# A change to a kernel

A Trainium2 kernel in raw Bass. Each change is traced through the code before it is run; then its result is given, and at the end why.

## The kernel

This version passes the check below. Parts that the changes do not touch are left out, as marked.

~~~python
from contextlib import ExitStack
import concourse.bass as bass
from concourse import mybir
P = 128
F32 = mybir.dt.float32
BF16 = mybir.dt.bfloat16
I32 = mybir.dt.int32
U32 = mybir.dt.uint32
ALU = mybir.AluOpType
ACT = mybir.ActivationFunctionType
AX = mybir.AxisListType
LN_EPS = 1e-5
LOWEST = -3.0e38
def wait_from_first(eng, sem, count):
    if isinstance(count, int) and count <= 0:
        return
    eng.wait_ge(sem, count)
def tower_kernel(nc, ids, A, B, WqT, WkT, WvT, WoT, bqkv, bo, WrT, W1, b1T, W2, b2, out):
    RANK, E = B.shape
    NX, _, EW = W1.shape
    T = ids.shape[0] * ids.shape[1]
    NB, S = 2, T // 2
    NT = T // P
    H, D = 16, E // 16
    NH2 = E // P
    CH = 512
    TC = CH // P
    NC = T // CH
    QT = S // P
    SUB = 4
    MID = EW // (NH2 * SUB)
    MH = MID // P
    KO = E // SUB
    CAP = int(1.5 * T / NX)
    SCALE = 1.0 / float(D) ** 0.5
    G = CH // 8
    assert CAP == P and NB * NX <= P and NC % 2 == 0 and G == 64 and 8 * D == P and H == D
    h_dram = nc.dram_tensor("h_dram", [T, E], F32).ap()
    qkv_dram = nc.dram_tensor("qkv_dram", [NC, 3, E, CH], F32).ap()
    xn_dram = nc.dram_tensor("xn_dram", [T, E], F32).ap()
    ctx = ExitStack()
    with ctx:
        def sb(name, shape, dt=F32):
            return ctx.enter_context(nc.sbuf_tensor(name, shape, dt))
        def sem(name):
            return ctx.enter_context(nc.semaphore(name))
        big = sb("big", [P, 4 * P * G])
        q_bd = [big[:, n * P * G:(n + 1) * P * G].rearrange("p (m g) -> p m g", g=G) for n in (0, 1)]
        v_bd = [big[:, n * P * G:(n + 1) * P * G].rearrange("p (m g) -> p m g", g=G) for n in (2, 3)]
# ... lines 50 to 53 left out
        k_op = sb("k_op", [P, 2, H, G])
        y_t = sb("y_t", [P, NH2, NB, H, P])
        work = sb("work", [P, 5760])
        ident = sb("ident", [P, P])
        eps = sb("eps", [P, 1])
        pad = sb("pad", [P, 2])
        ids_sb = sb("ids_sb", [P, NT], I32)
        b_sb = sb("b_sb", [2 * RANK, E])
        bqkv_sb = sb("bqkv_sb", [P, 3 * NH2])
        bo_sb = sb("bo_sb", [P, E])
        wo_sb = sb("wo_sb", [P, NH2, E])
        wr_sb = sb("wr_sb", [P, NH2, NX])
        b1_sb = sb("b1_sb", [P, NX * SUB * MH])
        bn6 = sb("bn6", [P, 2, 6])
        mean_var = sb("mean_var", [P, 2, 2])
        std = sb("std", [P, 2])
        rstd = sb("rstd", [P, 2])
        rows_sb = sb("rows_sb", [P, 2 * TC, RANK])
        def carve(base, at, n):
            return base[:, at:at + n], at + n
        at = 0
        wqkv_sb, at = carve(work, at, 3 * NH2 * E)
        wqkv_sb = wqkv_sb.rearrange("p (w h e) -> p w h e", w=3, h=NH2)
        xnT, at = carve(work, at, 2 * NH2 * CH)
        xnT = xnT.rearrange("p (k h t) -> p k h t", k=2, h=NH2)
        rowsT, at = carve(work, at, P)
        h_sb, at = carve(work, at, 2 * E)
        h_sb = h_sb.rearrange("p (k e) -> p k e", k=2)
        xn, at = carve(work, at, 2 * E)
        xn = xn.rearrange("p (k e) -> p k e", k=2)
        prob = sb("prob", [P, G, H])
        prob_t = sb("prob_t", [P, G * H])
        row_max = sb("row_max", [P, G])
        row_sum = sb("row_sum", [P, G])
        qkv_sb, at = carve(work, at, 2 * CH)
# ... lines 89 to 104 stand in the diff
        y_flat = y_t[:, :, :, :, :].rearrange("p w b h r -> p (w b h r)")
        at = 0
        top, at = carve(y_flat, at, CAP)
        top_at, at = carve(y_flat, at, CAP)
        top_atf, at = carve(y_flat, at, CAP)
        topT, at = carve(y_flat, at, P)
        topiT, at = carve(y_flat, at, P)
        b2_sb, at = carve(y_flat, at, WB * E)
        b2_sb = b2_sb.rearrange("p (k e) -> p k e", k=WB)
        flip, at = carve(y_flat, at, P)
        first_row, at = carve(y_flat, at, P)
        ones, at = carve(y_flat, at, P)
        sel_mask, at = carve(y_flat, at, NX)
        sel_v, at = carve(y_flat, at, NX)
        sel_max, at = carve(y_flat, at, NX)
        sel_w, at = carve(y_flat, at, NX)
        sel_if, at = carve(y_flat, at, NX)
        sel_rden, at = carve(y_flat, at, NX)
        rev_if, at = carve(y_flat, at, NX)
        tok_idx, at = carve(y_flat, at, NX)
        tok_idx = tok_idx.bitcast(I32)
        at = 0
        xg, at = carve(work, at, 4 * E)
        xg = xg.rearrange("p (k e) -> p k e", k=4)
        xgT, at = carve(work, at, 2 * E)
        xgT = xgT.rearrange("p (k e) -> p k e", k=2)
        act, at = carve(work, at, 2 * SUB * MH * P)
        act = act.rearrange("p (k s t) -> p k s t", k=2, t=P)
        y_sb, at = carve(work, at, 4 * E)
        y_sb = y_sb.rearrange("p (k e) -> p k e", k=4)
        assert at <= 5760
        bank = [ctx.enter_context(nc.psum_tensor(f"bank{i}", [P, CH], F32)) for i in range(4)]
        sc_ps = ctx.enter_context(nc.psum_tensor("sc_ps", [P, 2, CH], F32))
        pt_ps = ctx.enter_context(nc.psum_tensor("pt_ps", [P, 2, CH], F32))
        s_const = sem("s_const")
        s_id = sem("s_id")
        s_zero = sem("s_zero")
        s_ids = sem("s_ids")
        s_w = sem("s_w")
        s_rows = [sem(f"s_rows{k}") for k in range(8)]
        s_rowsT = sem("s_rowsT")
# ... lines 146 to 152 stand in the diff
        s_rstd = sem("s_rstd")
        s_xn = sem("s_xn")
        s_xT = sem("s_xT")
        s_xT_sb = sem("s_xT_sb")
# ... lines 157 to 163 stand in the diff
        s_exp = sem("s_exp")
        s_sum = sem("s_sum")
# ... lines 166 to 168 left out
        s_pt_sb = sem("s_pt_sb")
        s_pv = sem("s_pv")
# ... lines 171 to 178 stand in the diff
        t_mv = sem("t_mv")
        t_std = sem("t_std")
        t_rstd = sem("t_rstd")
        t_xn = sem("t_xn")
        t_xn_st = [sem(f"t_xn_st{k}") for k in range(2)]
        t_xT = sem("t_xT")
        t_xT_sb = sem("t_xT_sb")
        t_lg = sem("t_lg")
        t_lg_sb = sem("t_lg_sb")
        c_fill = sem("c_fill")
        c_top = sem("c_top")
        c_T = sem("c_T")
        c_T_sb = sem("c_T_sb")
        c_rev = sem("c_rev")
# ... lines 193 to 203 left out
        e_y = sem("e_y")
        e_yb = sem("e_yb")
# ... lines 206 to 213 stand in the diff
            eng.dma_start(w_slot[s][:, EW:WN], W2[bass.ds(e, 1), :, :].rearrange("a p n -> (a p) n")).then_inc(e_w[s], 16)
        def embed_chunks(eng, step):
            for c in range(4):
                step(c, c % 2, True, c >= 1, c >= 2)
            with eng.Fori(2, NC // 2) as i:
                for u in range(2):
                    step(2 * i + u, u, True, True, True)
            step(NC, 0, False, True, True)
            step(NC + 1, 1, False, False, True)
        @block.sync
        def _(sp):
            sp.dma_start(ids_sb[:, :], ids).then_inc(s_ids, 16)
            for k in range(2):
                sp.dma_start(b_sb[k * RANK:(k + 1) * RANK, :], B).then_inc(s_w, 16)
            for n, w in enumerate((WqT, WkT, WvT)):
                sp.dma_start(wqkv_sb[:, n, :, :], w.rearrange("(h p) e -> p h e", p=P)).then_inc(s_w, 16)
            sp.dma_start(bqkv_sb[:, :], bqkv).then_inc(s_w, 16)
            sp.dma_start(wo_sb[:, :, :], WoT.rearrange("(h p) e -> p h e", p=P)).then_inc(s_w, 16)
            sp.dma_start(wr_sb[:, :, :], WrT.rearrange("(h p) e -> p h e", p=P)).then_inc(s_w, 16)
            sp.dma_start(bo_sb[:, :], bo.to_broadcast([P, E])).then_inc(s_w, 16)
# ... lines 234 to 299 stand in the diff
                new = sp.snap(e + WS)
                sp.wait_ge(e_y, e + 1)
# ... lines 302 to 314 left out
        def _(pool):
            pool.memset(ident[:, :], 0.0).then_inc(s_id, 1)
            pool.memset(eps[:, :], LN_EPS).then_inc(s_const, 1)
# ... lines 318 to 320 left out
            for n in range(2):
                pool.memset(v_bd[n][:, :, :], 0.0).then_inc(s_zero, 1)
            pool.wait_ge(s_ids, 16)
            for t in range(NT):
                k = t % (2 * TC)
                if t >= 2 * TC:
                    pool.wait_ge(s_rowsT, (t - 2 * TC) // 2 + 1)
                pool.indirect_dma_start(out=rows_sb[:, k, :], out_offset=None, in_=A,
# ... lines 329 to 346 stand in the diff
            pool.wait_ge(s_id, 3)
            pool.affine_select(out=flip[:, :], in_=flip[:, :], compare_op=ALU.not_equal, fill=1.0,
                               base=1 - P, pattern=[[1, P]], channel_multiplier=1).then_inc(s_const, 1)
            pool.affine_select(out=first_row[:, :], in_=first_row[:, :], compare_op=ALU.not_equal, fill=1.0,
# ... lines 351 to 358 stand in the diff
                pool.indirect_dma_start(out=xg[:, e % 4, :], out_offset=None, in_=xn_dram,
                                        in_offset=bass.IndirectOffsetOnAxis(ap=tok_idx[:, e:e + 1], axis=0)
                                        ).then_inc(e_xg[e % 4], 16)
            def add_out(e):
# ... lines 363 to 365 left out
                pool.indirect_dma_start(out=out, out_offset=bass.IndirectOffsetOnAxis(ap=tok_idx[:, e:e + 1], axis=0),
                                        in_=y_sb[:, e % 4, :], in_offset=None, compute_op=ALU.add).then_inc(e_out, 16)
# ... lines 368 to 370 left out
                if e >= 2:
                    add_out(e - 2)
        @block.tensor
# ... lines 374 to 400 stand in the diff
                    last = pe.matmul(bank[2 + n % 2][:, :], wqkv_sb[:, n // 2, h, f:f + P], xnT[:, cp, h, :],
# ... lines 402 to 486 stand in the diff
            pe.wait_ge(s_const, 5)
            pe.wait_ge(c_T_sb, 2)
            pe.matmul(bank[2][:, 0:NX], flip[:, :], topT[:, 64:64 + NX], start=True, stop=True)
            pe.matmul(bank[2][:, 64:64 + NX], flip[:, :], topiT[:, 64:64 + NX], start=True, stop=True)
            pe.matmul(bank[2][:, 128:128 + NX], first_row[:, :], topT[:, 0:NX], start=True, stop=True)
# ... lines 492 to 494 left out
            pe.matmul(bank[3][:, 0:NX], ones[:, :], sel_w[:, :], start=True, stop=True).then_inc(c_sum, 1)
# ... lines 496 to 515 left out
            def down(e, k, s):
# ... lines 517 to 523 left out
                last.then_inc(e_y, 1)
# ... lines 525 to 531 left out
            with pe.Fori(1, NX // WS) as i:
                for s in range(WS):
                    expert(WS * i + s, s, i + 1)
            down(NX - 1, 1, WS - 1)
# ... lines 536 to 554 stand in the diff
                sc.wait_ge(s_qkv, 6 * c + n + 1)
                if not (isinstance(c, int) and c == 0 and n < 2):
                    sc.wait_ge(s_qkv_st[k], 16 * (3 * c + n // 2))
                src, dst = bank[2 + k][:, :], qkv_sb[:, k, :]
                if n // 2 == 2:
                    src = src.rearrange("p (g u) -> p g u", u=8)
                    dst = dst.rearrange("p (u g) -> p g u", u=8)
                sc.activation(dst, src, ACT.Identity, bias=bqkv_sb[:, n:n + 1]).then_inc(s_qkv_sb, 1)
            def exponentials(c):
                sc.wait_ge(s_sub, c + 1)
                sc.activation(prob[:, :, :], prob[:, :, :], ACT.Exp, scale=SCALE).then_inc(s_exp, 1)
            def prob_t_copy(c):
                sc.wait_ge(s_pt, c + 1)
                wait_from_first(sc, s_pv, c)
# ... lines 569 to 624 stand in the diff
            h_bank = [sc_ps[:, 0, :], sc_ps[:, 1, :], pt_ps[:, 0, :], pt_ps[:, 1, :]]
            def gelus(e, k):
                for half in range(2):
                    sc.wait_ge(e_h, 2 * e + half + 1)
                    if half == 0:
                        wait_from_first(sc, e_y, e - 1)
                    for q in range(4):
                        n = 4 * half + q
                        last = sc.activation(act[:, k, n, :], h_bank[2 * k + half][:, q * P:(q + 1) * P], ACT.Gelu,
                                             bias=b1_sb[:, bass.ds(e * SUB * MH + n, 1)])
                    last.then_inc(e_act, 1)
            for e in range(2):
                gelus(e, e)
            with sc.Fori(1, NX // 2) as i:
                for k in range(2):
                    gelus(2 * i + k, k)
        @block.vector
# ... lines 642 to 667 stand in the diff
                dve.tensor_reduce(row_max[:, :], scores_v, axis=AX.X, op=ALU.max).then_inc(s_max, 1)
                dve.wait_ge(s_max, c + 1)
                wait_from_first(dve, s_pt, c)
                dve.tensor_tensor(prob[:, :, :], scores_v, row_max[:, :].unsqueeze(2).to_broadcast([P, G, H]),
                                  ALU.subtract).then_inc(s_sub, 1)
            def probabilities(c):
                dve.wait_ge(s_exp, c + 1)
                dve.tensor_reduce(row_sum[:, :], prob[:, :, :], axis=AX.X, op=ALU.add).then_inc(s_sum, 1)
                dve.wait_ge(s_sum, c + 1)
                dve.reciprocal(row_sum[:, :], row_sum[:, :]).then_inc(s_rsum, 1)
                dve.wait_ge(s_rsum, c + 1)
# ... lines 679 to 716 stand in the diff
            def link(ins):
# ... lines 718 to 722 left out
            for n in range(steps):
                eight = top[0:LP, 8 * n:8 * n + 8]
                dve.max(eight, logits[0:LP, :]).then_inc(c_max, 1)
                dve.wait_ge(c_max, n + 1)
                dve.max_index(top_u[0:LP, 8 * n:8 * n + 8], eight, logits[0:LP, :]).then_inc(c_rep, 1)
                dve.match_replace(logits[0:LP, :], eight, logits[0:LP, :], LOWEST).then_inc(c_rep, 1)
# ... lines 729 to 773 left out
def kernel(x, L0_tok_A, L0_tok_B, L0_attn_Wq, L0_attn_bq, L0_attn_Wk, L0_attn_bk, L0_attn_Wv, L0_attn_bv,
# ... lines 775 to 780 left out
    x, A, B = np.asarray(x), np.asarray(L0_tok_A), np.asarray(L0_tok_B)
    E = B.shape[1]
    W1, W2 = np.asarray(L0_ffn_W1), np.asarray(L0_ffn_W2)
    NX, SUB, _, MID = W1.shape
# ... lines 785 to 804 left out
~~~

## The check

Each version is built for the chip and then run in the instruction-level simulator with its race detector on. The run must end, and the outputs must be finite and agree with the reference within bounds. A version can fail by a data race, a semaphore race, a deadlock, NaN or inf, wrong values, a read of memory that it has not written, or a refusal by the build. The simulator fills memory that was never written with NaN and refuses most reads of bytes that still belong to an earlier tile. The race detector takes semaphore waits and drains, with what follows from them, as order. Queue order serves between TensorE's matmuls and transposes, except in the row-tile case below; on another engine it does not order a compute instruction's write after an earlier compute instruction's read, whatever the distance. It also counts as data races, when nothing orders them, two engines on one PSUM bank and 32-partition quadrant, reads included; two matmuls from different row tiles of one tiling mode into one bank and quadrant; and two Pool instructions in which different Q7 cores both read or both write the same 16 partitions, the cores being counted from each operand's start partition. A wait on an engine's compute instruction covers its earlier compute instructions. Most reads of SBUF or PSUM bytes last written under another tensor's name are refused, padding included.

## Change 1, to the kernel above

~~~diff
--- before.py
+++ after.py
@@ -89,16 +89,13 @@
         qkv_sb = qkv_sb.rearrange("p (k t) -> p k t", k=2)
         assert at <= 5760
         at = 0
-        res_sb, at = carve(work, at, 2 * E)
-        res_sb = res_sb.rearrange("p (k e) -> p k e", k=2)
-        h2_sb, at = carve(work, at, 2 * E)
-        h2_sb = h2_sb.rearrange("p (k e) -> p k e", k=2)
-        xn2, at = carve(work, at, 2 * E)
-        xn2 = xn2.rearrange("p (k e) -> p k e", k=2)
-        att_sb, at = carve(work, at, 2 * E)
-        att_sb = att_sb.rearrange("p (k h r) -> p k h r", k=2, h=NH2)
+        res_sb, at = carve(work, at, 4 * E)
+        h2_sb, at = carve(work, at, 4 * E)
+        xn2, at = carve(work, at, 4 * E)
+        res_sb, h2_sb, xn2 = (v.rearrange("p (k n e) -> p k n e", k=2, n=2) for v in (res_sb, h2_sb, xn2))
         xn2T, at = carve(work, at, 2 * E)
-        xn2T = xn2T.rearrange("p (k e) -> p k e", k=2)
+        xn2T = xn2T.rearrange("p (h t) -> p h t", h=NH2)
+        att_sb = prob[:, :, :].rearrange("p g h -> p (g h)").rearrange("p (k h n r) -> p k h n r", k=2, h=NH2, n=2)
         logits, at = carve(work, at, S)
         LP = 64 + NX
         assert at <= 5760
@@ -146,7 +143,7 @@
         s_rowsT_sb = sem("s_rowsT_sb")
         s_h = sem("s_h")
         s_h_sb = sem("s_h_sb")
-        s_h_st = [sem(f"s_h_st{k}") for k in range(2)]
+        s_h_st = sem("s_h_st")
         s_bn = sem("s_bn")
         s_mv = sem("s_mv")
         s_std = sem("s_std")
@@ -157,7 +154,8 @@
         s_qkv = sem("s_qkv")
         s_qkv_sb = sem("s_qkv_sb")
         s_qkv_st = [sem(f"s_qkv_st{k}") for k in range(2)]
-        s_ops = [sem(f"s_ops{k}") for k in range(2)]
+        s_qk = [sem(f"s_qk{k}") for k in range(2)]
+        s_v = [sem(f"s_v{k}") for k in range(2)]
         s_sc = sem("s_sc")
         s_max = sem("s_max")
         s_sub = sem("s_sub")
@@ -171,8 +169,8 @@
         s_y = sem("s_y")
         t_att = sem("t_att")
         t_res = [sem(f"t_res{k}") for k in range(2)]
+        t_res_b = sem("t_res_b")
         t_o = sem("t_o")
-        t_add = sem("t_add")
         t_h2 = sem("t_h2")
         t_h2_st = [sem(f"t_h2_st{k}") for k in range(2)]
         t_bn = sem("t_bn")
@@ -206,8 +204,6 @@
         e_y_sb = sem("e_y_sb")
         e_out = sem("e_out")
         block = ctx.enter_context(nc.Block())
-        PROJ = ((0,), (1, 2), (3, 4), (5,))
-        OPS = 16 * 24
         prob_f = prob[:, :, :].rearrange("p g h -> p (g h)")
         def load_weights(eng, e, s):
             eng.dma_start(w_slot[s][:, 0:EW], W1[bass.ds(e, 1), :, :].rearrange("a p n -> (a p) n")).then_inc(e_w[s], 16)
@@ -234,66 +230,77 @@
             sp.dma_start(b1_sb[:, :], b1T).then_inc(s_w, 16)
             h_rows = h_dram.rearrange("(c b t u) e -> c t b u e", b=8, t=8, u=8)
             def store_h(c, j):
-                k = j % 2
-                sp.wait_ge(s_h_sb, c * TC + j + 1)
-                for tt in range(2):
-                    if j == TC - 1 and tt == 1:
-                        wait_from_first(sp, s_pv, c - 2)
-                    sp.dma_start(h_rows[bass.ds(c, 1), 2 * j + tt, :, :, :].rearrange("c b u e -> (c b) u e"),
-                                 h_sb[G * tt:G * tt + G, k, :]).then_inc(s_h_st[k], 16)
+                sp.wait_ge(s_h_sb, 2 * c + j + 1)
+                for n in range(4):
+                    k, tt = n // 2, n % 2
+                    sp.dma_start(h_rows[bass.ds(c, 1), 4 * j + n, :, :, :].rearrange("c b u e -> (c b) u e"),
+                                 h_sb[G * tt:G * tt + G, k, :]).then_inc(s_h_st, 16)
             def store_qkv(c, n):
                 sp.wait_ge(s_qkv_sb, 6 * c + n + 1)
                 sp.dma_start(qkv_dram[bass.ds(c, 1), n // 2, (n % 2) * P:(n % 2) * P + P, :]
                              .rearrange("c f t -> (c f) t"), qkv_sb[:, n % 2, :]).then_inc(s_qkv_st[n % 2], 16)
-            def load_operands(c, cp):
+            def operand_source(c, w, t):
+                return qkv_dram[bass.ds(c, 1), w, :, G * t:G * t + G]
+            def load_qk(c, cp):
+                sp.wait_ge(s_qkv_st[0], 48 * c + 32)
+                sp.wait_ge(s_qkv_st[1], 48 * c + 32)
+                for t in range(8):
+                    r = slice(D * t, D * t + D)
+                    sp.dma_start(q_bd[cp][r, H * t:H * t + H, :],
+                                 operand_source(c, 0, t).rearrange("c (h d) g -> (c d) h g", d=D)).then_inc(s_qk[cp], 16)
+                    sp.dma_start(k_op[r, cp, :, :],
+                                 operand_source(c, 1, t).rearrange("c (h d) g -> (c d) h g", d=D)).then_inc(s_qk[cp], 16)
+            def load_v(c, cp):
                 sp.wait_ge(s_qkv_st[0], 48 * (c + 1))
                 sp.wait_ge(s_qkv_st[1], 48 * (c + 1))
                 for t in range(8):
-                    r = slice(D * t, D * t + D)
-                    src = [qkv_dram[bass.ds(c, 1), w, :, G * t:G * t + G] for w in range(3)]
-                    sp.dma_start(q_bd[cp][r, H * t:H * t + H, :], src[0].rearrange("c (h d) g -> (c d) h g", d=D)
-                                 ).then_inc(s_ops[cp], 16)
-                    sp.dma_start(k_op[r, cp, :, :], src[1].rearrange("c (h d) g -> (c d) h g", d=D)
-                                 ).then_inc(s_ops[cp], 16)
-                    sp.dma_start(v_bd[cp][r, D * t:D * t + D, :], src[2].rearrange("c (h d) g -> (c h) d g", d=D)
-                                 ).then_inc(s_ops[cp], 16)
+                    sp.dma_start(v_bd[cp][D * t:D * t + D, D * t:D * t + D, :],
+                                 operand_source(c, 2, t).rearrange("c (h d) g -> (c h) d g", d=D)).then_inc(s_v[cp], 16)
             def sp_step(c, cp, front, project, attend):
-                for j in range(TC):
-                    if front:
-                        store_h(c, j)
-                    if project:
-                        for n in PROJ[j]:
-                            store_qkv(c - 1, n)
+                if isinstance(c, int) and c == 1:
+                    sp.wait_ge(s_zero, 4)
+                if front:
+                    store_h(c, 0)
                 if project:
-                    if isinstance(c, int) and c == 1:
-                        sp.wait_ge(s_zero, 4)
-                    if not front:
-                        sp.wait_ge(s_pv, c - 2)
-                    load_operands(c - 1, 1 - cp)
+                    for n in range(4):
+                        store_qkv(c - 1, n)
+                    wait_from_first(sp, s_pv, c - 2)
+                    load_qk(c - 1, 1 - cp)
+                if front:
+                    store_h(c, 1)
+                if project:
+                    for n in range(4, 6):
+                        store_qkv(c - 1, n)
+                    load_v(c - 1, 1 - cp)
             embed_chunks(sp, sp_step)
             sp.wait_ge(s_pv, NC)
             for s in range(WS):
                 sp.dma_start(w_slot[s][:, 0:EW], W1[s, :, :]).then_inc(e_w[s], 16)
                 sp.dma_start(w_slot[s][:, EW:WN], W2[s, :, :]).then_inc(e_w[s], 16)
-            for k in range(2):
-                sp.wait_ge(s_h_st[k], 2 * 16 * NT // 2)
-            def load_res(t, k):
-                wait_from_first(sp, t_add, t - 1)
-                sp.dma_start(res_sb[:, k, :], h_dram[bass.ds(t * P, P), :]).then_inc(t_res[k], 16)
-            def store_tile(t, k):
-                sp.wait_ge(t_h2, t + 1)
-                sp.dma_start(out[bass.ds(t * P, P), :], h2_sb[:, k, :]).then_inc(t_h2_st[k], 16)
-                sp.wait_ge(t_xn, t + 1)
-                sp.dma_start(xn_dram[bass.ds(t * P, P), :], xn2[:, k, :]).then_inc(t_xn_st[k], 16)
+            sp.wait_ge(s_h_st, 64 * NT // 2)
+            def load_res(p, k):
+                wait_from_first(sp, t_h2, p - 1)
+                sp.dma_start(res_sb[:, k, :, :], h_dram[bass.ds(p * 2 * P, 2 * P), :].rearrange("(n p) e -> p n e", p=P)
+                             ).then_inc(t_res[k], 16)
+            def store_pair(p, k):
+                sp.wait_ge(t_h2, p + 1)
+                sp.dma_start(out[bass.ds(p * 2 * P, 2 * P), :].rearrange("(n p) e -> p n e", p=P), h2_sb[:, k, :, :]
+                             ).then_inc(t_h2_st[k], 16)
+                sp.wait_ge(t_xn, p + 1)
+                sp.dma_start(xn_dram[bass.ds(p * 2 * P, 2 * P), :].rearrange("(n p) e -> p n e", p=P), xn2[:, k, :, :]
+                             ).then_inc(t_xn_st[k], 16)
             load_res(0, 0)
             load_res(1, 1)
-            with sp.Fori(0, NT // 2 - 1) as i:
-                for k in range(2):
-                    store_tile(2 * i + k, k)
+            for k in range(2):
+                store_pair(k, k)
+                load_res(k + 2, k)
+            with sp.Fori(1, NT // 4 - 1) as i:
+                for k in range(2):
+                    store_pair(2 * i + k, k)
                     load_res(2 * i + k + 2, k)
             for k in range(2):
-                store_tile(NT - 2 + k, k)
-            sp.wait_ge(t_att, NT)
+                store_pair(NT // 2 - 2 + k, k)
+            sp.wait_ge(t_att, NT // 2)
             for e in range(WB):
                 sp.dma_start(b2_sb[:, e, :], b2[e:e + 1, :].to_broadcast([P, E])).then_inc(e_b2[e], 16)
             def refill(e, s):
@@ -329,18 +336,24 @@
                                         in_offset=bass.IndirectOffsetOnAxis(ap=ids_sb[:, t:t + 1], axis=0)
                                         ).then_inc(s_rows[k], 16)
             pool.wait_ge(s_y, 2 * NC)
-            def lay_tile(t, b, tt, k):
-                wait_from_first(pool, t_o, t - 1)
-                pool.tensor_copy(att_sb[:, k, :, :],
-                                 y_t[:, :, bass.ds(b, 1), bass.ds(tt, 1), :].rearrange("p h b t r -> p h (b t r)")
+            def lay_pair(p, b, pp, k):
+                wait_from_first(pool, t_o, p - 1)
+                pool.tensor_copy(att_sb[:, k, :, :, :].rearrange("p h n r -> p h (n r)"),
+                                 y_t[:, :, bass.ds(b, 1), bass.ds(2 * pp, 2), :].rearrange("p h b n r -> p h (b n r)")
                                  ).then_inc(t_att, 1)
-            lay_tile(0, 0, 0, 0)
-            lay_tile(1, 0, 1, 1)
-            with pool.Fori(1, NT // 2) as i:
-                for k in range(2):
-                    t = 2 * i + k
-                    lay_tile(t, t // QT, t % QT, k)
-            pool.wait_ge(t_att, NT)
+            def bias_pair(p, k):
+                pool.wait_ge(t_res[k], 16 * ((p - k) // 2 + 1))
+                pool.tensor_tensor(res_sb[:, k, :, :], res_sb[:, k, :, :], bo_sb[:, :].unsqueeze(1).to_broadcast([P, 2, E]),
+                                   ALU.add).then_inc(t_res_b, 1)
+            for k in range(2):
+                lay_pair(k, 0, k, k)
+                bias_pair(k, k)
+            with pool.Fori(1, NT // 4) as i:
+                for k in range(2):
+                    p = 2 * i + k
+                    lay_pair(p, p // (QT // 2), p % (QT // 2), k)
+                    bias_pair(p, k)
+            pool.wait_ge(t_att, NT // 2)
             pool.memset(flip[:, :], 0.0).then_inc(s_id, 1)
             pool.memset(first_row[:, :], 0.0).then_inc(s_id, 1)
             pool.memset(ones[:, :], 1.0).then_inc(s_const, 1)
@@ -351,8 +364,8 @@
                                base=0, pattern=[[0, P]], channel_multiplier=1).then_inc(s_const, 1)
             pool.wait_ge(c_done, 2)
             for k in range(2):
-                pool.wait_ge(t_xn_st[k], 16 * NT // 2)
-                pool.wait_ge(t_h2_st[k], 16 * NT // 2)
+                pool.wait_ge(t_xn_st[k], 16 * NT // 4)
+                pool.wait_ge(t_h2_st[k], 16 * NT // 4)
             def fetch(e):
                 if e >= 4:
                     pool.wait_ge(e_xgT, e - 3)
@@ -374,27 +387,30 @@
         def _(pe):
             pe.wait_ge(s_const, 2)
             pe.wait_ge(s_w, 16 * 10)
-            def embed(t, j, slot, use):
-                k = j % 2
-                if k == 0:
-                    pe.wait_ge(s_rows[slot], 16 * use)
-                    pe.wait_ge(s_rows[slot + 1], 16 * use)
-                    wait_from_first(pe, s_xT_sb, t - 1)
-                    pe.transpose(bank[0][:, 0:P], rows_sb[:, slot:slot + 2, :].rearrange("p k r -> p (k r)"),
-                                 ident[:, :]).then_inc(s_rowsT, 1)
-                    pe.wait_ge(s_rowsT_sb, t // 2 + 1)
-                else:
-                    wait_from_first(pe, s_xT_sb, t - 1)
-                r = slice(RANK * k, RANK * k + RANK)
-                pe.matmul(bank[k][:, 0:E], rowsT[r, :], b_sb[r, :], start=True, stop=True).then_inc(s_h, 1)
-            def xn_transpose(t, k):
-                pe.wait_ge(s_xn, t + 1)
+            def rows_transpose(c, cp, j):
+                slot = cp * TC + 2 * j
+                pe.wait_ge(s_rows[slot], 16 * ((c - cp) // 2 + 1))
+                pe.wait_ge(s_rows[slot + 1], 16 * ((c - cp) // 2 + 1))
+                wait_from_first(pe, s_h_sb, 2 * c + j)
+                pe.transpose(bank[0][:, 0:P], rows_sb[:, slot:slot + 2, :].rearrange("p k r -> p (k r)"),
+                             ident[:, :]).then_inc(s_rowsT, 1)
+            def embed(c, j):
+                pe.wait_ge(s_rowsT_sb, 2 * c + j + 1)
+                for k in range(2):
+                    r = slice(RANK * k, RANK * k + RANK)
+                    last = pe.matmul(bank[0][:, k * E:(k + 1) * E], rowsT[r, :], b_sb[r, :], start=True, stop=True)
+                last.then_inc(s_h, 1)
+            def xn_transpose(c, j):
+                pe.wait_ge(s_xn, 2 * c + j + 1)
+                wait_from_first(pe, s_xT_sb, 2 * c + j)
                 for h in range(NH2):
-                    last = pe.transpose(bank[k][:, h * P:(h + 1) * P], xn[:, k, h * P:(h + 1) * P], ident[:, :])
+                    for k in range(2):
+                        last = pe.transpose(bank[1][:, (2 * h + k) * P:(2 * h + k + 1) * P],
+                                            xn[:, k, h * P:(h + 1) * P], ident[:, :])
                 last.then_inc(s_xT, 1)
             def project(c, cp, n):
                 if n == 0:
-                    pe.wait_ge(s_xT_sb, (c + 1) * TC)
+                    pe.wait_ge(s_xT_sb, 2 * c + 2)
                 wait_from_first(pe, s_qkv_sb, 6 * c + n - 1)
                 f = (n % 2) * P
                 for h in range(NH2):
@@ -402,85 +418,100 @@
                                      start=(h == 0), stop=(h == NH2 - 1))
                 last.then_inc(s_qkv, 1)
             def scores(c, cp):
-                pe.wait_ge(s_ops[cp], OPS * ((c - cp) // 2 + 1))
-                wait_from_first(pe, s_y, 2 * c)
+                pe.wait_ge(s_qk[cp], 16 * 16 * ((c - cp) // 2 + 1))
+                wait_from_first(pe, s_sub, c)
                 for g in range(G):
                     last = pe.matmul(sc_ps[:, g // 32, (g % 32) * H:(g % 32 + 1) * H], q_bd[cp][:, :, g],
                                      k_op[:, cp, :, g], start=True, stop=True)
                 last.then_inc(s_sc, 1)
             def prob_transpose(c):
                 pe.wait_ge(s_prob, c + 1)
-                wait_from_first(pe, s_pt_sb, c)
+                wait_from_first(pe, s_y, 2 * c)
                 for b in range(8):
                     last = pe.transpose(pt_ps[:, b // 4, (b % 4) * P:(b % 4 + 1) * P], prob_f[:, b * P:(b + 1) * P],
                                         ident[:, :])
                 last.then_inc(s_pt, 1)
             def value_product(c, cp):
+                pe.wait_ge(s_v[cp], 16 * 8 * ((c - cp) // 2 + 1))
                 pe.wait_ge(s_pt_sb, c + 1)
                 for t in range(8):
                     for b in range(8):
                         g = 8 * t + b
-                        last = pe.matmul(sc_ps[:, g // 32, (g % 32) * H:(g % 32 + 1) * H], v_bd[cp][:, :, g],
+                        last = pe.matmul(pt_ps[:, g // 32, (g % 32) * H:(g % 32 + 1) * H], v_bd[cp][:, :, g],
                                          prob_t[:, b * P + t * H:b * P + (t + 1) * H], start=True, stop=True)
                 last.then_inc(s_pv, 1)
             def pe_step(c, cp, front, proj, attend):
+                if front:
+                    rows_transpose(c, cp, 0)
+                if proj:
+                    xn_transpose(c - 1, 1)
+                if front:
+                    embed(c, 0)
+                if proj:
+                    project(c - 1, 1 - cp, 0)
+                    project(c - 1, 1 - cp, 1)
                 if attend:
                     scores(c - 2, cp)
-                for j in range(TC):
-                    t = c * TC + j
-                    if front:
-                        embed(t, j, cp * TC + j, (c - cp) // 2 + 1)
-                    if j > 0 and front:
-                        xn_transpose(t - 1, (j - 1) % 2)
-                    if j == 0 and proj:
-                        xn_transpose(t - 1, 1)
-                    if proj:
-                        for n in PROJ[j]:
-                            project(c - 1, 1 - cp, n)
+                if front:
+                    rows_transpose(c, cp, 1)
+                    xn_transpose(c, 0)
+                    embed(c, 1)
+                if proj:
+                    for n in (2, 3, 4):
+                        project(c - 1, 1 - cp, n)
                 if attend:
                     prob_transpose(c - 2)
+                if proj:
+                    project(c - 1, 1 - cp, 5)
+                if attend:
                     value_product(c - 2, cp)
             embed_chunks(pe, pe_step)
             pe.wait_ge(s_y, 2 * NC)
             pe.wait_ge(s_qkv_sb, 6 * NC)
-            def wo_product(t, k):
-                pe.wait_ge(t_att, t + 1)
-                wait_from_first(pe, t_add, t - 1)
+            def wo_product(p, k):
+                pe.wait_ge(t_att, p + 1)
+                wait_from_first(pe, t_h2, p - 1)
+                for n in range(2):
+                    for h in range(NH2):
+                        last = pe.matmul(bank[2 + k][:, n * E:(n + 1) * E], att_sb[:, k, h, n, :], wo_sb[:, h, :],
+                                         start=(h == 0), stop=(h == NH2 - 1))
+                last.then_inc(t_o, 1)
+            def xn2_transpose(p, k):
+                pe.wait_ge(t_xn, p + 1)
+                wait_from_first(pe, t_xT_sb, p - 1)
                 for h in range(NH2):
-                    last = pe.matmul(bank[2 + k][:, 0:E], att_sb[:, k, h, :], wo_sb[:, h, :],
-                                     start=(h == 0), stop=(h == NH2 - 1))
-                last.then_inc(t_o, 1)
-            def xn2_transpose(t, k):
-                pe.wait_ge(t_xn, t + 1)
-                wait_from_first(pe, t_xT_sb, t - 1)
+                    for n in range(2):
+                        last = pe.transpose(bank[k][:, (2 * h + n) * P:(2 * h + n + 1) * P],
+                                            xn2[:, k, n, h * P:(h + 1) * P], ident[:, :])
+                last.then_inc(t_xT, 1)
+            def router(p, k, b):
+                pe.wait_ge(t_xT_sb, p + 1)
+                wait_from_first(pe, t_lg_sb, p - 1)
                 for h in range(NH2):
-                    last = pe.transpose(bank[k][:, h * P:(h + 1) * P], xn2[:, k, h * P:(h + 1) * P], ident[:, :])
-                last.then_inc(t_xT, 1)
-            def router(t, k, b):
-                pe.wait_ge(t_xT_sb, t + 1)
-                wait_from_first(pe, t_lg_sb, t - 1)
-                ps = sc_ps[64 * b:64 * b + NX, k, 0:P]
-                for h in range(NH2):
-                    last = pe.matmul(ps, wr_sb[:, h, :], xn2T[:, k, h * P:(h + 1) * P],
+                    last = pe.matmul(sc_ps[64 * b:64 * b + NX, k, 0:2 * P], wr_sb[:, h, :], xn2T[:, h, :],
                                      start=(h == 0), stop=(h == NH2 - 1))
                 last.then_inc(t_lg, 1)
+            HP = QT // 2
             wo_product(0, 0)
-            for b in range(NB):
-                for t, k in ((b * QT + 1, 1),):
-                    wo_product(t, k)
-                    xn2_transpose(t - 1, 1 - k)
-                    router(t - 1, 1 - k, b)
-                with pe.Fori(1, QT // 2) as i:
-                    for k in range(2):
-                        t = b * QT + 2 * i + k
-                        wo_product(t, k)
-                        xn2_transpose(t - 1, 1 - k)
-                        router(t - 1, 1 - k, b)
-                if b == 0:
-                    wo_product(QT, 0)
-                xn2_transpose((b + 1) * QT - 1, 1)
-                router((b + 1) * QT - 1, 1, b)
-            pe.wait_ge(t_lg_sb, NT)
+            wo_product(1, 1)
+            for k in range(2):
+                xn2_transpose(k, k)
+                wo_product(k + 2, k)
+                router(k, k, 0)
+            with pe.Fori(1, HP // 2) as i:
+                for k in range(2):
+                    xn2_transpose(2 * i + k, k)
+                    wo_product(2 * i + k + 2, k)
+                    router(2 * i + k, k, 0)
+            with pe.Fori(HP // 2, HP - 1) as i:
+                for k in range(2):
+                    xn2_transpose(2 * i + k, k)
+                    wo_product(2 * i + k + 2, k)
+                    router(2 * i + k, k, 1)
+            for k in range(2):
+                xn2_transpose(NT // 2 - 2 + k, k)
+                router(NT // 2 - 2 + k, k, 1)
+            pe.wait_ge(t_lg_sb, NT // 2)
             pe.wait_ge(c_top, 2)
             pe.transpose(bank[0][:, 0:LP], top[0:LP, :], ident[0:LP, 0:LP]).then_inc(c_T, 1)
             pe.transpose(bank[1][:, 0:LP], top_atf[0:LP, :], ident[0:LP, 0:LP]).then_inc(c_T, 1)
@@ -536,19 +567,17 @@
         @block.scalar
         def _(sc):
             def h_copy(c, j):
-                t, k = c * TC + j, j % 2
-                sc.wait_ge(s_h, t + 1)
-                wait_from_first(sc, s_xn, t - 1)
-                if not (isinstance(c, int) and c == 0 and j < 2):
-                    sc.wait_ge(s_h_st[k], 32 * (c * (TC // 2) + j // 2))
-                sc.activation(h_sb[:, k, :], bank[k][:, 0:E], ACT.Identity).then_inc(s_h_sb, 1)
-            def root(t, k):
-                sc.wait_ge(s_mv, t + 1)
-                sc.activation(std[:, k:k + 1], mean_var[:, k, 1:2], ACT.Sqrt, bias=eps[:, :]).then_inc(s_std, 1)
+                sc.wait_ge(s_h, 2 * c + j + 1)
+                wait_from_first(sc, s_xn, 2 * c + j)
+                wait_from_first(sc, s_h_st, 64 * (2 * c + j))
+                sc.activation(h_sb[:, :, :].rearrange("p k e -> p (k e)"), bank[0][:, :], ACT.Identity).then_inc(s_h_sb, 1)
+            def root(c, j):
+                sc.wait_ge(s_mv, 4 * c + 2 * j + 2)
+                sc.activation(std[:, :], mean_var[:, :, 1], ACT.Sqrt, bias=eps[:, :]).then_inc(s_std, 1)
             def xT_copy(c, cp, j):
-                sc.wait_ge(s_xT, c * TC + j + 1)
+                sc.wait_ge(s_xT, 2 * c + j + 1)
                 wait_from_first(sc, s_qkv, 6 * (c - 1))
-                sc.activation(xnT[:, cp, :, j * P:(j + 1) * P], bank[j % 2][:, 0:E].rearrange("p (h t) -> p h t", h=NH2),
+                sc.activation(xnT[:, cp, :, j * 2 * P:(j + 1) * 2 * P], bank[1][:, :].rearrange("p (h t) -> p h t", h=NH2),
                               ACT.Identity).then_inc(s_xT_sb, 1)
             def bias_add(c, n):
                 k = n % 2
@@ -569,56 +598,76 @@
                 sc.activation(prob_t[:, :], pt_ps[:, :, :].rearrange("p a x -> p (a x)"), ACT.Identity).then_inc(s_pt_sb, 1)
             def y_out(c, batch, part):
                 sc.wait_ge(s_pv, c + 1)
-                pv = sc_ps[:, :, :].rearrange("p a x -> p (a x)").rearrange("p (t w b h) -> p w b t h", w=2, b=8, h=H)
+                pv = pt_ps[:, :, :].rearrange("p a x -> p (a x)").rearrange("p (t w b h) -> p w b t h", w=2, b=8, h=H)
                 yv = y_t[:, :, :, :, :].rearrange("p w b h (c q r) -> p w b c q r h", q=8, r=4)
                 for w in range(2):
                     dst = yv[:, w, bass.ds(batch, 1), bass.ds(part, 1), :, :, :].rearrange("p b c q r h -> p (b c q) r h")
                     sc.activation(dst, pv[:, w, :, :, :], ACT.Identity).then_inc(s_y, 1)
             def act_step(c, cp, front, proj, attend):
-                for j in range(TC):
-                    if front:
-                        h_copy(c, j)
-                        root(c * TC + j, j % 2)
-                    if j > 0 and front:
-                        xT_copy(c, cp, j - 1)
-                    if j == 0 and proj:
-                        xT_copy(c - 1, 1 - cp, TC - 1)
-                    if proj:
-                        for n in PROJ[j]:
-                            bias_add(c - 1, n)
-                    if attend and j == 1:
-                        exponentials(c - 2)
+                if proj:
+                    xT_copy(c - 1, 1 - cp, 1)
+                if front:
+                    h_copy(c, 0)
+                if proj:
+                    bias_add(c - 1, 0)
+                if front:
+                    root(c, 0)
+                if proj:
+                    bias_add(c - 1, 1)
+                if front:
+                    xT_copy(c, cp, 0)
+                    h_copy(c, 1)
+                if attend:
+                    exponentials(c - 2)
+                if proj:
+                    bias_add(c - 1, 2)
+                if front:
+                    root(c, 1)
+                if proj:
+                    bias_add(c - 1, 3)
+                    bias_add(c - 1, 4)
                 if attend:
                     prob_t_copy(c - 2)
+                if proj:
+                    bias_add(c - 1, 5)
+                if attend:
                     y_out(c - 2, (c - 2) // (NC // NB), (c - 2) % (NC // NB))
             embed_chunks(sc, act_step)
-            def root2(t, k):
-                sc.wait_ge(t_mv, t + 1)
-                sc.activation(std[:, k:k + 1], mean_var[:, k, 1:2], ACT.Sqrt, bias=eps[:, :]).then_inc(t_std, 1)
-            def xn2T_copy(t, k):
-                sc.wait_ge(t_xT, t + 1)
-                wait_from_first(sc, t_lg, t - 1)
-                sc.activation(xn2T[:, k, :], bank[k][:, 0:E], ACT.Identity).then_inc(t_xT_sb, 1)
-            def logits_out(t, k, b, tt):
-                sc.wait_ge(t_lg, t + 1)
-                sc.activation(logits[64 * b:64 * b + NX, bass.ds(tt * P, P)], sc_ps[64 * b:64 * b + NX, k, 0:P],
+            def root2(p):
+                sc.wait_ge(t_mv, 2 * p + 2)
+                sc.activation(std[:, :], mean_var[:, :, 1], ACT.Sqrt, bias=eps[:, :]).then_inc(t_std, 1)
+            def xn2T_copy(p, k):
+                sc.wait_ge(t_xT, p + 1)
+                wait_from_first(sc, t_lg, p)
+                sc.activation(xn2T[:, :, :], bank[k][:, :].rearrange("p (h t) -> p h t", h=NH2), ACT.Identity
+                              ).then_inc(t_xT_sb, 1)
+            def logits_out(p, k, b, pp):
+                sc.wait_ge(t_lg, p + 1)
+                sc.activation(logits[64 * b:64 * b + NX, bass.ds(pp * 2 * P, 2 * P)], sc_ps[64 * b:64 * b + NX, k, 0:2 * P],
                               ACT.Identity).then_inc(t_lg_sb, 1)
+            HP = QT // 2
             sc.wait_ge(c_fill, 1)
-            root2(0, 0)
-            for b in range(NB):
-                root2(b * QT + 1, 1)
-                xn2T_copy(b * QT, 0)
-                logits_out(b * QT, 0, b, 0)
-                with sc.Fori(1, QT // 2) as i:
-                    for k in range(2):
-                        t = b * QT + 2 * i + k
-                        root2(t, k)
-                        xn2T_copy(t - 1, 1 - k)
-                        logits_out(t - 1, 1 - k, b, 2 * i + k - 1)
-                if b == 0:
-                    root2(QT, 0)
-                xn2T_copy((b + 1) * QT - 1, 1)
-                logits_out((b + 1) * QT - 1, 1, b, QT - 1)
+            root2(0)
+            for k in range(2):
+                root2(k + 1)
+                xn2T_copy(k, k)
+                logits_out(k, k, 0, k)
+            with sc.Fori(1, HP // 2) as i:
+                for k in range(2):
+                    root2(2 * i + k + 1)
+                    xn2T_copy(2 * i + k, k)
+                    logits_out(2 * i + k, k, 0, 2 * i + k)
+            with sc.Fori(HP // 2, HP - 1) as i:
+                for k in range(2):
+                    root2(2 * i + k + 1)
+                    xn2T_copy(2 * i + k, k)
+                    logits_out(2 * i + k, k, 1, 2 * i + k - HP)
+            for k in range(2):
+                p = NT // 2 - 2 + k
+                if k == 0:
+                    root2(p + 1)
+                xn2T_copy(p, k)
+                logits_out(p, k, 1, p - HP)
             sc.wait_ge(c_dve, 8)
             sc.activation(sel_w[:, :], sel_v[:, :], ACT.Exp).then_inc(c_exp, 1)
             sc.wait_ge(c_done, 2)
@@ -642,26 +691,28 @@
         def _(dve):
             for n in range(2):
                 dve.memset(q_bd[n][:, :, :], 0.0).then_inc(s_zero, 1)
-            def rowsT_copy(t):
-                dve.wait_ge(s_rowsT, t // 2 + 1)
-                wait_from_first(dve, s_h, t)
+            def rowsT_copy(c, j):
+                dve.wait_ge(s_rowsT, 2 * c + j + 1)
+                wait_from_first(dve, s_h, 2 * c + j)
                 dve.tensor_copy(rowsT[:, :], bank[0][:, 0:P]).then_inc(s_rowsT_sb, 1)
-            def norm(src, dst, k, t, m_bn, m_mv, m_std, m_rstd, m_out):
-                dve.bn_stats(bn6[:, k, :], src).then_inc(m_bn, 1)
-                dve.wait_ge(m_bn, t + 1)
+            def norm(src, dst, p, m_bn, m_mv, m_std, m_rstd, m_out):
+                for k in range(2):
+                    dve.bn_stats(bn6[:, k, :], src[:, k, :]).then_inc(m_bn, 1)
+                dve.wait_ge(m_bn, 2 * p + 2)
                 dve.memset(pad[:, 0:1], 0.0)
-                dve.bn_aggr(mean_var[:, k, :], bn6[:, k, :]).then_inc(m_mv, 1)
-                dve.wait_ge(m_std, t + 1)
-                dve.reciprocal(rstd[:, k:k + 1], std[:, k:k + 1]).then_inc(m_rstd, 1)
-                dve.wait_ge(m_rstd, t + 1)
-                dve.tensor_scalar(dst, src, mean_var[:, k, 0:1], rstd[:, k:k + 1], ALU.subtract,
-                                  ALU.mult).then_inc(m_out, 1)
-            def tile_norm(t, k):
-                if k == 0:
-                    rowsT_copy(t)
-                dve.wait_ge(s_h_sb, t + 1)
-                wait_from_first(dve, s_xT, t - 1)
-                norm(h_sb[:, k, :], xn[:, k, :], k, t, s_bn, s_mv, s_std, s_rstd, s_xn)
+                for k in range(2):
+                    dve.bn_aggr(mean_var[:, k, :], bn6[:, k, :]).then_inc(m_mv, 1)
+                dve.wait_ge(m_std, p + 1)
+                dve.reciprocal(rstd[:, :], std[:, :]).then_inc(m_rstd, 1)
+                dve.wait_ge(m_rstd, p + 1)
+                for k in range(2):
+                    last = dve.tensor_scalar(dst[:, k, :], src[:, k, :], mean_var[:, k, 0:1], rstd[:, k:k + 1],
+                                             ALU.subtract, ALU.mult)
+                last.then_inc(m_out, 1)
+            def pair_norm(c, j):
+                dve.wait_ge(s_h_sb, 2 * c + j + 1)
+                wait_from_first(dve, s_xT, 2 * c + j)
+                norm(h_sb, xn, 2 * c + j, s_bn, s_mv, s_std, s_rstd, s_xn)
             scores_v = sc_ps[:, :, :].rearrange("p a (g h) -> p (a g) h", h=H)
             def less_max(c):
                 dve.wait_ge(s_sc, c + 1)
@@ -679,38 +730,40 @@
                 dve.tensor_tensor(prob[:, :, :], prob[:, :, :], row_sum[:, :].unsqueeze(2).to_broadcast([P, G, H]),
                                   ALU.mult).then_inc(s_prob, 1)
             def dve_step(c, cp, front, proj, attend):
-                for j in range(TC):
-                    if front:
-                        tile_norm(c * TC + j, j % 2)
-                    if attend and j == 0:
-                        less_max(c - 2)
-                    if attend and j == 2:
-                        probabilities(c - 2)
+                if front:
+                    rowsT_copy(c, 0)
+                    pair_norm(c, 0)
+                if attend:
+                    less_max(c - 2)
+                if front:
+                    rowsT_copy(c, 1)
+                if attend:
+                    probabilities(c - 2)
+                if front:
+                    pair_norm(c, 1)
             embed_chunks(dve, dve_step)
             dve.wait_ge(s_pv, NC)
-            for k in range(2):
-                dve.wait_ge(s_h_st[k], 32 * NT // 2)
+            dve.wait_ge(s_h_st, 64 * NT // 2)
             dve.memset(logits[0:64, :], LOWEST).then_inc(c_fill, 1)
-            def out_tile(t, k):
-                dve.wait_ge(t_o, t + 1)
-                dve.wait_ge(t_res[k], 16 * ((t - k) // 2 + 1))
-                if not (isinstance(t, int) and t < 2):
-                    dve.wait_ge(t_h2_st[k], 16 * ((t - k) // 2))
-                dve.tensor_tensor(h2_sb[:, k, :], bank[2 + k][:, 0:E], res_sb[:, k, :], ALU.add).then_inc(t_add, 1)
-                dve.wait_ge(t_add, t + 1)
-                dve.tensor_tensor(h2_sb[:, k, :], h2_sb[:, k, :], bo_sb[:, :], ALU.add).then_inc(t_h2, 1)
-                dve.wait_ge(t_h2, t + 1)
-                if not (isinstance(t, int) and t < 2):
-                    dve.wait_ge(t_xn_st[k], 16 * ((t - k) // 2))
-                wait_from_first(dve, t_xT, t - 1)
-                norm(h2_sb[:, k, :], xn2[:, k, :], k, t, t_bn, t_mv, t_std, t_rstd, t_xn)
-            for k in range(2):
-                out_tile(k, k)
-            with dve.Fori(1, NT // 2) as i:
-                for k in range(2):
-                    out_tile(2 * i + k, k)
-            dve.wait_ge(t_lg_sb, NT)
-            dve.wait_ge(t_att, NT)
+            def out_pair(p, k):
+                dve.wait_ge(t_o, p + 1)
+                dve.wait_ge(t_res_b, p + 1)
+                if not (isinstance(p, int) and p < 2):
+                    dve.wait_ge(t_h2_st[k], 16 * ((p - k) // 2))
+                dve.tensor_tensor(h2_sb[:, k, :, :], bank[2 + k][:, :].rearrange("p (n e) -> p n e", n=2),
+                                  res_sb[:, k, :, :], ALU.add).then_inc(t_h2, 1)
+                dve.wait_ge(t_h2, p + 1)
+                if not (isinstance(p, int) and p < 2):
+                    dve.wait_ge(t_xn_st[k], 16 * ((p - k) // 2))
+                wait_from_first(dve, t_xT, p - 1)
+                norm(h2_sb[:, k, :, :], xn2[:, k, :, :], p, t_bn, t_mv, t_std, t_rstd, t_xn)
+            for k in range(2):
+                out_pair(k, k)
+            with dve.Fori(1, NT // 4) as i:
+                for k in range(2):
+                    out_pair(2 * i + k, k)
+            dve.wait_ge(t_lg_sb, NT // 2)
+            dve.wait_ge(t_att, NT // 2)
             steps = CAP // 8
             top_u = top_at[:, :].bitcast(U32)
             chain = [0]
~~~

### Trace

1. Hunks in order.
- Carving: `res_sb`, `h2_sb`, `xn2` become 4*E wide (pairs), `xn2T` is single-buffered, and `att_sb` moves into `prob`.
- Semaphores: `s_h_st` becomes one, `s_ops` splits into `s_qk` and `s_v`, `t_add` goes, `t_res_b` is new.
- SP: `store_h` handles a pair, operand loads split, residual loads and stores are in pairs.
- Pool: `lay_pair`, plus a new `bias_pair` on `res_sb`.
- PE: `rows_transpose`, two-matmul `embed` into bank 0, `xn_transpose` into bank 1; `value_product` now writes `pt_ps`; pairwise tail.
- ACT and DVE: the matching copies, roots, norms and step orders.

2. Sizes. `H == D` and `D = E // 16` give E = 256 and NH2 = 2. CH = 512, TC = 4. `rows_sb[:, slot:slot + 2, :]` is flattened to 2*RANK columns and transposed into `bank[0][:, 0:P]`, which has 128 partitions, so RANK = 64. CAP == 128 gives T = 128*NX/1.5. NX = 48 gives T = 4096, NT = 32, NC = 8, S = 2048. T is not printed, but this choice satisfies every assert.

3. Space in `work`. 3*1024 + 512 + 2048 = 5632 fp32, or 22528 bytes, against 5760 fp32, or 23040 bytes. It fits. `att_sb` needs 2*2*2*128 = 1024 elements, and `prob` has 64*16 = 1024.

4. Is `att_sb` in `prob` free when Pool writes? `pool.wait_ge(s_y, 2 * NC)` follows ACT's last `y_out`, which waits on `s_pv`, and PE signals that after its last `prob_transpose`. Closed.

5. `store_h` and `h_copy`. Trip (0,0): four stores raise `s_h_st` to 64. `h_copy(0,1)` waits for 64*(0+1) = 64. The last group ends at 16 groups * 64 = 1024, and `64 * NT // 2` = 1024. The next group cannot be issued before that wait passes, so no increment of another group can fill it. Block index 4j+n with k = n//2 and tt = n%2 equals 2*(2j+k)+tt, the old order.

6. Operand loads. After stores 0..3 of chunk c each `s_qkv_st` has been issued 48c+32, the exact count waited for. `load_qk` raises `s_qk` by 16*16 = 256 and `load_v` raises `s_v` by 8*16 = 128; both PE waits use those multiples. Overwriting `q_bd` and `v_bd` is held by `wait_from_first(sp, s_pv, c - 2)`, covering chunk c-3, the last user of that slot.

7. Bank 0 across engines. `rows_transpose(c, cp, j)` waits `s_h_sb` for 2c+j, so ACT's previous read is done. `rowsT_copy` reads after `s_rowsT`. `embed` waits `s_rowsT_sb` for 2c+j+1. PE, DVE and ACT are ordered.

8. Bank 0 inside `embed`. The old code wrote `bank[k][:, 0:E]`, so the two rank halves used different banks. The new one runs, for k = 0 and 1:
`pe.matmul(bank[0][:, k * E:(k + 1) * E], rowsT[r, :], b_sb[r, :], start=True, stop=True)`, with `r = slice(RANK * k, RANK * k + RANK)`.
For k = 0 the operands lie on partitions 0..63; for k = 1 on 64..127. The Trainium skill's TensorE page says the row position follows the operands' start partition, so these are row tiles 0 and 64 of the same 64-row mode, and such tiles run concurrently.
Outputs are columns 0..255 and 256..511, together exactly the 2 KiB bank 0, on all four quadrants. Do disjoint columns help? No. The Trainium skill's PSUM page says two TensorE writes from different row tiles of one tiling mode into one bank and quadrant collide, and software must order them.

9. Does a wait order the pair? `embed` waits `s_rowsT_sb` before the loop only, and `last.then_inc(s_h, 1)` comes after it. Between k = 0 and k = 1 there is no wait and no increment. Queue order is the only relation, and across row tiles it does not serve. This holds at c = 0, j = 0 and at every later call.

10. Bank 1 and `xnT`. `xn_transpose` is full 128-row and waits `s_xT_sb` for 2c+j. Blocks 2h+k match ACT's `(h t)` view and the slice `j*2*P`. Closed.

11. `pt_ps` and `sc_ps`. `scores(c)` waits `s_sub` c, and the DVE subtract is the last reader. `prob_transpose(c)` waits `s_y` 2c; `value_product` waits `s_pt_sb` c+1 before overwriting. `y_out` reads after `s_pv`. Closed.

12. Circular waits in a middle step c. ACT's `h_copy(c,1)` needs `embed(c,1)`, which needs DVE's `rowsT_copy(c,1)`, placed before `probabilities(c-2)`, so the exponentials queued behind `h_copy(c,1)` block nothing. It also needs `s_h_st` 64*(2c+1), from `store_h(c,0)`, first in SP's step. `bias_add` 4 and 5 need stores 2 and 3, issued before `load_qk`. No cycle.

13. Norm counts. Two increments per pair on `s_bn` and `s_mv` match 2p+2 and 4c+2j+2. In the tail, `dve.wait_ge(m_bn, 2 * p + 2)` covers the earlier `tensor_scalar` reads of `mean_var`, and the `m_std` wait covers those of `rstd`.

14. Tail. `bias_pair` waits `t_res[k]` for 16*((p-k)//2+1), uses SBUF only, and signals `t_res_b`, which `out_pair` awaits. `load_res(p)` waits `t_h2` for p-1, the last reader of that slot. `wo_product` has K = 128 and waits `t_h2` for p-1 before reusing its bank. `xn2T` is guarded by `wait_from_first(sc, t_lg, p)`. The router loops cover p = 2..7 for b = 0, 8..13 for b = 1, then 14 and 15; logits offsets follow. `t_xn_st[k]` ends at 16*8 = 128 = `16 * NT // 4`. These close.

15. Weighing. The only fault found is the unordered pair of row-tile matmuls into bank 0 in `embed`. It is met in the first embedding pair, on every schedule, before any later phase runs. Values could well be right in simulation, but the race detector counts this pair as a data race. The forecast is a data race on PSUM bank 0.

Verdict before the run: it fails with a data race (chance of passing: 5 in 100).

### Result

The version failed with a data race.

~~~text
PsumBankConflict: PSUM bank conflict (core 0): PE WRITE(bank0) and the earlier PE WRITE(bank0) both use PSUM bank 0, partitions 0-31, and nothing orders them: the earlier instruction is PE instruction #2 and engine PE is only synchronized with PE instructions through #1. PSUM collision: two Tensor Engine matmuls from different row tiles (stationary operands at SBUF partitions 0 and 64, tiling mode 64x128) write the same PSUM bank quadrant (partitions 0-127 and 0-127) without ordering. The PE array runs different row tiles of one tiling mode concurrently; on trn2 this is NRT error 1004 (PSUM_COLLISION) at 4 or more fp32 columns per matmul and silently wrong sums at 1-2 columns.
Prior Instruction I-1749 :  PE Matmult wait:S[s_rowsT_sb]>=1 out=[dt.float32@bank0_set:[[512, 128], [1, 256]]] in=[dt.float32@b_sb_set:[[256, 64], [1, 256]], dt.float32@work_set+3584:[[5760, 64], [1, 128]]] start_tensor_calc=True stop_tensor_calc=True tile_size=(64, 128) tile_position=(0, 0) 
Current Instruction I-1750 :  PE Matmult out=[dt.float32@bank0_set+256:[[512, 128], [1, 256]]] in=[dt.float32@b_sb_set+16384:[[256, 64], [1, 256]], dt.float32@work_set+372224:[[5760, 64], [1, 128]]] start_tensor_calc=True stop_tensor_calc=True tile_size=(64, 128) tile_position=(64, 0)  update:S[s_h]++1
~~~

## Trying a fix

Steps 8 and 9 found this fault. I-1749 and I-1750 are the k = 0 and k = 1 matmuls of `embed`, at row tiles (0, 0) and (64, 0). They write `bank0` at offsets 0 and 256, and PE is synchronized only through #1. The second needs a wait on the first's completion.

~~~diff
--- before.py
+++ after.py
@@ -144,4 +144,5 @@
         s_h = sem("s_h")
         s_h_sb = sem("s_h_sb")
+        s_h_half = sem("s_h_half")
         s_h_st = sem("s_h_st")
         s_bn = sem("s_bn")
@@ -399,6 +400,8 @@
                 for k in range(2):
                     r = slice(RANK * k, RANK * k + RANK)
-                    last = pe.matmul(bank[0][:, k * E:(k + 1) * E], rowsT[r, :], b_sb[r, :], start=True, stop=True)
-                last.then_inc(s_h, 1)
+                    if k == 1:
+                        pe.wait_ge(s_h_half, 2 * c + j + 1)
+                    pe.matmul(bank[0][:, k * E:(k + 1) * E], rowsT[r, :], b_sb[r, :], start=True, stop=True
+                              ).then_inc((s_h_half, s_h)[k], 1)
             def xn_transpose(c, j):
                 pe.wait_ge(s_xn, 2 * c + j + 1)
~~~

The k = 0 matmul now signals `s_h_half` on completion, and the k = 1 matmul waits for `2 * c + j + 1`, one increment per pair. Both stay in bank 0, and `s_h` keeps one increment per pair, so other counts stand. The next increment follows the wait on PE, so neither a semaphore race nor a cycle arises. No space is added. The remaining risk is a fault that the early stop hid, perhaps in the paired tail or in left-out lines. Chance of passing: 85 in 100.

The patched version passed the check.

The run confirms that one wait between the two matmuls of `embed` removes the race and that the later phases pass. The patched version was not run on a chip. The patch cures the fault: the k = 1 matmul starts only after the k = 0 matmul completes. It gives up the overlap of the two row tiles. Separate banks would also keep this pair apart, but then `h_copy` could no longer read one whole bank 0, and a half in bank 1 would have to be ordered against `xn_transpose` and `xT_copy`, which use that bank.

## Why change 1 failed

The deciding rule stands in the check and on the Trainium skill's PSUM page: queue order does not serve between different row tiles of one tiling mode in one bank and quadrant. The kernel before the change has the same two row tiles, but it writes `bank[k][:, 0:E]`, so two separate banks protected the pair. A chip would be harmed too: the same page gives error 1004 as measured at 4 or more fp32 columns per matmul, and each of these has E.

The trace in hindsight. The forecast was right, and steps 8 and 9 decided it. The message confirms E = 256 and RANK = 64 through its operands, and the pair at the first `s_rowsT_sb` wait. The totals in steps 3, 5 and 14 rest on the choice NX = 48, T = 4096 in step 2, which the printed lines do not fix. The clearances in steps 4 to 6 and 10 to 14 lie past the stop of the failing run; the patched version passed with those lines unchanged, so the check found no fault there.

To carry over. When matmuls with K of 64 or less are packed into fewer PSUM banks, check the start partitions of their operands: two different row tiles of one tiling mode may not write one bank and quadrant unless a wait or a drain orders them, even in disjoint columns.
